# A change to a kernel

A Trainium2 kernel in raw Bass. Each change is traced through the code before it is run; then its result is given, and at the end why.

## The inputs

From the reference program:

~~~python
kernel_name = 'mk_flamingo_gated_d2_seqx_r8_62fad8'
~~~

The reference program's inputs, by name, type and shape:

~~~text
x: float32 [128, 64, 128]
ctx_1024: float32 [128, 64, 128]
mask_BxS2_bf0: bool [128, 64]
g_xattn: float32 [2]
g_ffn: float32 [2]
L0_xattn_Wq: float32 [128, 128]
L0_xattn_bq: float32 [128]
L0_xattn_Wk: float32 [128, 128]
L0_xattn_bk: float32 [128]
L0_xattn_Wv: float32 [128, 128]
L0_xattn_bv: float32 [128]
L0_xattn_Wo: float32 [128, 128]
L0_xattn_bo: float32 [128]
L0_ffn_W1: float32 [8, 128, 512]
L0_ffn_b1: float32 [8, 512]
L0_ffn_W2: float32 [8, 512, 128]
L0_ffn_b2: float32 [8, 128]
L0_ffn_Wr: float32 [128, 8]
L0_ffn_br: float32 [8]
L1_xattn_Wq: float32 [128, 128]
L1_xattn_bq: float32 [128]
L1_xattn_Wk: float32 [128, 128]
L1_xattn_bk: float32 [128]
L1_xattn_Wv: float32 [128, 128]
L1_xattn_bv: float32 [128]
L1_xattn_Wo: float32 [128, 128]
L1_xattn_bo: float32 [128]
L1_ffn_sim_matrix: float32 [128, 16]
L1_ffn_gates: float32 [16]
L1_ffn_q_proj: float32 [16, 128, 128]
L1_ffn_k_proj: float32 [16, 128, 128]
L1_ffn_v_proj: float32 [16, 128, 128]
L1_ffn_o_proj: float32 [16, 128, 128]
~~~

## The kernel

This version passes the check below. Parts that the changes do not touch are left out, as marked.

~~~python
from contextlib import ExitStack
import numpy as np
import concourse.bass as bass
from concourse import mybir
ALU = mybir.AluOpType
ACT = mybir.ActivationFunctionType
AX_X = mybir.AxisListType.X
F32 = mybir.dt.float32
F32R = mybir.dt.float32r
BF16 = mybir.dt.bfloat16
I32 = mybir.dt.int32
U32 = mybir.dt.uint32
U8 = mybir.dt.uint8
P = 128
SEQS, LEN, D = 128, 64, 128
N = SEQS * LEN
HEADS, HD = 16, 8
UNIT = 256
UNITS = N // UNIT
QUADS = 4
E0, F0 = 8, 512
E1 = 16
FJ = F0 // P
RING0 = 6
SCALED = 6
SPLIT = 2 * P
MAXIMA = (0, 1, 2, 3)
# ... lines 28 to 34 stand in the diff
ROWW = 2 * D + 1
CHUNK = 32
MASKED = -(2.0 ** 126)
EPS = 1e-5
SCALE = float(np.float32(1.0) / np.sqrt(np.float32(HD)))
SCALE_H = float(1.0 / np.sqrt(np.float32(D)))
VW = HD + 1
class Steps:
    def __init__(self, eng, sem, unit, per_unit):
        self.eng, self.sem, self.unit, self.per_unit, self.n = eng, sem, unit, per_unit, 0
    def free(self, ins):
        self.n += 1
        ins.then_inc(self.sem, 1)
    def wait(self, n=None):
        self.eng.wait_ge(self.sem, self.unit * self.per_unit + (self.n if n is None else n))
    def __call__(self, ins):
        self.free(ins)
        self.wait()
    def end(self):
        assert self.n == self.per_unit, (self.n, self.per_unit)
def bcast(ap, n, at):
    return ap.unsqueeze(at).broadcast_to(list(ap.shape[:at]) + [n] + list(ap.shape[at:]))
def by_dim(ap):
    return ap.rearrange("c (j r d) -> c j d r", j=QUADS, d=HD)
def flamingo(nc, a, out):
    ctx = ExitStack()
    with ctx:
        ctx.enter_context(nc.allow_non_contiguous_dma("small constant loads"))
        def sb(name, shape, dt=F32):
# ... lines 64 to 74 left out
        earlier = sb("earlier", [P, P], BF16)
# ... lines 76 to 141 left out
        xr = [sb(f"xr{b}", [P, 2, ROWW + 7]) for b in range(2)]
# ... lines 143 to 222 left out
        m1 = bank("m1")
# ... lines 224 to 228 left out
        names = ("vec_ln", "pool_ln", "xn_ready", "residual_ready",
                 "xc_in_psum", "xcT_ready", "qk_in_psum", "k_ready", "qk_ready", "keys_placed", "v_in_psum", "v_ready", "scores_in_psum",
                 "max_ready", "scores_ready", "exp_ready", "probT_in_psum", "probT_ready", "pv_in_psum",
# ... lines 232 to 234 left out
        only = ({"exp8_ready"}, {"pad_row_ready", "pool_pad"})
# ... lines 236 to 265 left out
        def exists(unit):
            return not isinstance(unit, int) or 0 <= unit < UNITS
        def wait(eng, semaphore, count):
            if not isinstance(count, int) or count > 0:
                eng.wait_ge(semaphore, count)
# ... lines 271 to 324 left out
        def slot_exists(sl):
            return not isinstance(sl, int) or 0 <= sl < SLOTS
        def zero_rows(eng, experts):
            eng.wait_ge(routed["zero"], 1)
            for pair in (experts[0:2], experts[2:4]):
                rows = [eng.value_load(padi[0:1, e:e + 1], min_val=0, max_val=E0 * REGION - P) for e in pair]
# ... lines 331 to 335 left out
        def _(sp):
# ... lines 337 to 341 left out
            def place_keys(v):
                q = s[1]
                sp.wait_ge(q["k_ready"], v + 1)
# ... lines 345 to 356 left out
            def body0(u, par):
                q = s[0]
                if exists(u + 3) and not (isinstance(u, int) and u < -1):
# ... lines 360 to 364 left out
                if isinstance(u, int):
# ... lines 366 to 438 left out
        def _(g):
# ... lines 440 to 521 left out
            def residual(layer, v, par):
                q = s[layer]
                if layer == 0 and isinstance(v, int) and v == 0:
# ... lines 525 to 541 left out
            def body0(u, par):
# ... lines 543 to 549 left out
                if exists(u - 2):
                    g.wait_ge(route["pos_ready"], u - 1)
                    apart(g)
                    for t in range(2):
                        g.indirect_dma_start(
                            out=sorted_in[:, :],
                            out_offset=bass.IndirectOffsetOnAxis(ap=posi[par][:, t:t + 1], axis=0),
                            in_=xr[par][:, t, 0:ROWW], in_offset=None,
                            bounds_check=E0 * REGION - 1, oob_is_err=True).then_inc(scattered[par], 16)
                if isinstance(u, int) and u == 0:
                    upper_consts()
                if isinstance(u, int) and u == 1:
# ... lines 562 to 659 left out
        def _(act):
# ... lines 661 to 664 left out
            act.dma_start(sgate[:, :], a["L1_ffn_gates"].partition_broadcast(P)).then_inc(load["scalar"], 16)
            act.wait_ge(load["scalar"], 48)
            act.activation(tg[:, :], graw[:, :], ACT.Tanh).then_inc(setup["scalar"], 1)
            act.activation(sgate[:, :], sgate[:, :], ACT.Exp, scale=-1.0).then_inc(setup["scalar"], 1)
            act.wait_ge(setup["first_steps"], 4)
            def copy_xcT(v, par):
                if exists(v):
                    q = s[0]
                    act.wait_ge(q["xc_in_psum"], v + 1)
                    wait(act, q["v_in_psum"], v - 1)
                    wait(act, ctx_stored[par], 8 * (v - par))
                    act.activation(xcT[par][:, :, :].rearrange("p a n -> p (a n)"), m0[:, :], ACT.Copy)\
                        .then_inc(q["xcT_ready"], 1)
            def copy_xT(v):
                if exists(v):
                    q = s[1]
                    act.wait_ge(q["xc_in_psum"], v + 1)
                    wait(act, q["qk_in_psum"], v - 1)
                    act.activation(xcT[v % 2][:, 0, :], m0[:, 0:256], ACT.Copy).then_inc(q["xcT_ready"], 1)
            def keys(layer, v):
                q = s[layer]
                if exists(v):
                    if v < 2:
                        act.wait_ge(f["first_keys"], v + 1)
                        wait(act, q["keys_placed"], 64 * v)
                    else:
                        act.wait_ge(q["qk_in_psum"], v + 1)
                        wait(act, q["keys_placed"], 64 * v)
# ... lines 693 to 704 stand in the diff
            def queries(layer, v):
                q = s[layer]
                if exists(v):
                    act.wait_ge(q["qk_in_psum"], v + 1)
                    wait(act, q["scores_in_psum"], 4 * v)
                    act.activation(qT[:, :], m1[:, 0:256], ACT.Identity,
                                   bias=bcol[:, 2 * layer:2 * layer + 1]).then_inc(q["qk_ready"], 1)
            def copy_v(q, v, par):
                if exists(v):
                    act.wait_ge(q["v_in_psum"], v + 1)
                    wait(act, q["pv_in_psum"], v - 1)
                    for half in range(2):
                        rows = slice(64 * half, 64 * half + 64)
                        ins = act.activation(
                            vb[par][rows, :, :, half, 0:HD],
                            m0[rows, 0:256].rearrange("p (s r d) -> p s r d", s=4, r=8),
                            ACT.Copy)
                    ins.then_inc(q["v_ready"], 1)
            def exp_quad(q, v, j):
                if exists(v):
                    act.wait_ge(q["scores_ready"], 4 * v + LOWER_SUBTRACTED.index(j) + 1)
                    wait(act, q["probT_in_psum"], 4 * v - 3 + j)
                    act.activation(prob[j][:, :, :, :].rearrange("p t r k -> p (t r k)"), s_bank[j][:, :],
                                   ACT.Exp, scale=SCALE).then_inc(q["exp_ready"], 1)
            def apply_norm(layer, v, par):
                q = s[layer]
                if exists(v):
                    act.wait_ge(q["pool_ln"], 4 * v + 4)
                    wait(act, q["xc_in_psum"], v)
                    for t in range(2):
                        ins = act.activation(xn[:, t, :], xin[par][:, t, :], ACT.Identity,
                                             bias=shift[:, 1, t:t + 1], scale=rstd[:, t:t + 1])
                    ins.then_inc(q["xn_ready"], 1)
            def apply_second_norm(layer, u, src, dst):
                q = s[layer]
                if exists(u):
                    act.wait_ge(q["pool_ln2"], 4 * u + 4)
                    wait(act, q["x1T_in_psum"], u)
                    for t in range(2):
                        ins = act.activation(dst(t), src(t), ACT.Identity, bias=shiftb[:, 1, t:t + 1],
                                             scale=rstdb[:, t:t + 1])
                    ins.then_inc(q["xn2_ready"], 1)
            def copy_pT(q, u, j):
                if exists(u):
                    act.wait_ge(q["probT_in_psum"], 4 * u + j + 1)
                    wait(act, q["pv_in_psum"], u)
                    act.activation(pT[j][:, :, :, :], tb[:, :].rearrange("p (r t n) -> p r t n", r=2, t=2),
                                   ACT.Copy).then_inc(q["probT_ready"], 1)
            def small_exp(w):
                if exists(w):
                    act.wait_ge(s[0]["logits_ready"], w + 1)
                    act.activation(ex[:, :, 0:E0], lg[:, :, 0:E0], ACT.Exp).then_inc(s[0]["exp8_ready"], 1)
            def copy_x1T(w):
                if exists(w):
                    act.wait_ge(s[0]["x1T_in_psum"], w + 1)
                    act.activation(x1T[:, :, :], m0[:, 0:256].rearrange("p (t n) -> p t n", t=2), ACT.Copy)\
# ... lines 761 to 780 stand in the diff
            act.wait_ge(setup["pad_in_psum"], 1)
            act.activation(pad_keys[:, :], tb[:, 0:SEQS], ACT.Copy).then_inc(setup["pad_keys"], 1)
            act.activation(warm[:, :], eps[:, :], ACT.Gelu)
            keys(1, 0)
            act.wait_ge(routed["table"], 1)
            def slot(sl, n, par, rnd):
                if slot_exists(sl + 1):
                    e = expert_of(act, sl + 1)
                    act.wait_ge(b["hT_in_psum"], sl + 2)
                    wait(act, b["y_in_psum"], sl)
                    for j in range(FJ):
                        cols = slice(P * j, P * j + P)
                        ins = act.activation(hT[1 - par][:, cols], s_bank[1 - par][:, cols], ACT.Gelu,
                                             bias=b1_cols[:, bass.ds(e * FJ + j, 1)])
                    ins.then_inc(b["hT_ready"], 1)
            def load_rows(rows, n):
                act.dma_start(proj_raw[:, rows, n, :],
                              a[f"L1_ffn_{'qkvo'[n]}_proj"][rows].rearrange("e c n -> c e n"))\
                    .then_inc(load["proj"], 16)
            def first_slots(sl, n, par, rnd):
                slot(sl, n, par, rnd)
                if isinstance(sl, int) and 0 <= sl < 4:
                    load_rows(slice(0, 2), sl)
            def load_proj(i, n):
                if n == 0:
                    act.wait_ge(load["proj"], i * 64)
                load_rows(bass.ds(i * 2, 2), n)
            slots(act, first_slots, load=load_proj)
            act.activation(warm[:, :], eps[:, :], ACT.Exp)
            def exp_bank(v, j):
                if exists(v):
                    q = s[1]
                    act.wait_ge(q["scores_ready"], 4 * v + SUBTRACTED.index(j) + 1)
                    wait(act, q["probT_in_psum"], 4 * v - 3 + j)
                    act.activation(prob[j][:, :, :, :].rearrange("p t r k -> p (t r k)"), s_bank[j][:, :],
                                   ACT.Exp, scale=SCALE).then_inc(q["exp_ready"], 1)
# ... lines 817 to 865 left out
            def body1(u):
# ... lines 867 to 871 left out
                apply_second_norm(1, u + 1, lambda t: x3[(u + 1) % 5][:, t, :], lambda t: hn[:, t, :])
# ... lines 873 to 875 left out
                queries(1, u + 3)
# ... lines 877 to 880 left out
                copy_pT(q, u + 2, 0)
# ... lines 882 to 885 left out
                copy_pT(q, u + 2, 1)
                copy_pT(q, u + 2, 2)
# ... lines 888 to 890 left out
                copy_pT(q, u + 2, 3)
# ... lines 892 to 908 left out
            queries(1, 0)
# ... lines 910 to 913 left out
            queries(1, 1)
            copy_pT(q, 0, 0)
            exp_bank(0, 2)
            copy_pT(q, 0, 1)
            exp_bank(0, 3)
            copy_pT(q, 0, 2)
            copy_pT(q, 0, 3)
# ... lines 921 to 924 left out
            copy_pT(q, 1, 0)
            exp_bank(1, 2)
            exp_bank(1, 3)
            copy_pT(q, 1, 1)
            apply_second_norm(1, 0, lambda t: x3[0][:, t, :], lambda t: hn[:, t, :])
            copy_pT(q, 1, 2)
            copy_hidden(0)
            copy_pT(q, 1, 3)
            queries(1, 2)
# ... lines 934 to 939 left out
        def _(v):
# ... lines 941 to 991 left out
            def first_rows(layer, w, par):
                q = s[layer]
                if exists(w):
                    v.wait_ge(x_loaded[layer][par], (8 + 8 * layer) * (w - par + 2))
                    wait(v, q["xn_ready"], w)
                    apart(v)
                    stats_rows(q["vec_ln"], xin[par], st6)
# ... lines 999 to 1001 left out
            def second_rows(layer, u, x):
                q = s[layer]
                if exists(u):
                    v.wait_ge(q["x_mid_ready"], u + 1)
                    wait(v, q["xn2_ready"], u)
                    if layer == 1:
                        wait(v, f["nrm_ready"], u)
                    apart(v)
                    stats_rows(q["vec_ln2"], x, st6b)
# ... lines 1011 to 1013 left out
            def max_quad(q, w, j):
                if exists(w):
                    v.wait_ge(q["scores_in_psum"], 4 * w + j + 1)
                    v.tensor_reduce(mx[:, j, :], s_bank[j][:, :].rearrange("p (a k) -> p a k", k=LEN), AX_X, ALU.max)\
                        .then_inc(q["max_ready"], 1)
            def turn_heads(q, u):
                if exists(u):
                    v.wait_ge(q["pv_in_psum"], u + 1)
                    v.transpose(turned[:, :, :, :].rearrange("p r b c -> p (r b c)"), po[:, :])\
                        .then_inc(q["vec_heads"], 1)
# ... lines 1024 to 1041 left out
            def normalise(q, u):
                turn_heads(q, u)
# ... lines 1044 to 1054 left out
            def router_logits(w):
                if exists(w):
                    v.wait_ge(s[0]["logits_in_psum"], w + 1)
                    v.tensor_tensor(lg[:, :, 0:E0], m1[:, 0:2 * E0].rearrange("p (t e) -> p t e", t=2),
                                    bcast(brb[:, :], 2, 1), ALU.add).then_inc(route["router_steps"], 1)
# ... lines 1060 to 1072 left out
            def router_onehot(w):
                if exists(w):
                    v.wait_ge(route["router_steps"], ROUTER * w + ROUTER)
                    v.tensor_tensor(onehot[:, :, :], iota[:, :, 0:E0], topi[:, :, 0:1].broadcast_to([P, 2, E0]),
                                    ALU.is_equal).then_inc(route["onehot_ready"], 1)
                    v.tensor_tensor(lg[:, :, 0:E0], lg[:, :, 0:E0], top[:, :, 0:1].broadcast_to([P, 2, E0]),
                                    ALU.subtract).then_inc(s[0]["logits_ready"], 1)
# ... lines 1080 to 1084 left out
            def router_rank(w):
                if exists(w):
                    v.wait_ge(route["rank_in_psum"], w + 1)
                    v.tensor_tensor(seen[:, 0, :], seen[:, 1, :], onehot[:, 1, :], ALU.add)\
                        .then_inc(route["rank_steps"], 1)
                    v.tensor_tensor(rank[:, :, :], m1[:, 0:2 * E0].rearrange("p (t e) -> p t e", t=2),
                                    bcast(region0[:, :], 2, 1), ALU.add).then_inc(route["rank_steps"], 1)
            def router_sum(w):
                if exists(w):
                    v.wait_ge(s[0]["exp8_ready"], w + 1)
                    v.tensor_reduce(den[:, :], ex[:, :, 0:E0], AX_X, ALU.add).then_inc(route["rank_steps"], 1)
            def router_select(w):
                if exists(w):
                    v.wait_ge(route["rank_steps"], RANK * w + 2)
                    v.tensor_tensor(rsel[:, :, :], rank[:, :, :], onehot[:, :, :], ALU.mult)\
                        .then_inc(route["rank_steps"], 1)
            def router_gate(w):
                if exists(w):
                    v.wait_ge(route["rank_steps"], RANK * w + 3)
                    v.reciprocal(gate[:, :], den[:, :]).then_inc(route["rank_steps"], 1)
            def router_row(w):
                if exists(w):
                    v.wait_ge(route["rank_steps"], RANK * w + 4)
                    v.tensor_reduce(posf[:, :], rsel[:, :, :], AX_X, ALU.add).then_inc(route["rank_steps"], 1)
            def router_place(w, par):
                if exists(w):
                    v.wait_ge(route["rank_steps"], RANK * w + 5)
                    v.tensor_scalar(xr[par][:, :, 2 * D], gate[:, :], tg[:, 2:3], None, ALU.mult)
                    v.wait_ge(route["rank_steps"], RANK * w + RANK)
                    v.tensor_copy(place[:, bass.ds(w, 1), :], posf[:, :].unsqueeze(1))
# ... lines 1115 to 1149 stand in the diff
            units(v, body0)
            v.wait_ge(setup["consts"], 3)
            v.wait_ge(routed["count_in_psum"], 1)
            v.tensor_tensor(padi[:, :], m1[:, 0:E0], row_no[:, :], ALU.add).then_inc(routed["zero"], 1)
            step = Steps(v, routed["vector"], 0, 0)
            step(v.tensor_scalar(tilesi[:, :], m1[:, 0:E0], P / 2 - 0.5, 1.0 / P, ALU.add, ALU.mult))
            own = slice(E0 // 2, E0 // 2 + E0)
            step(v.tensor_copy(tend[0][:, own], tilesi[:, :]))
            step.free(v.tensor_copy(tiles[:, :], tilesi[:, :]))
            for k, d in enumerate((1, 2, 4)):
                src, dst = tend[k % 2], tend[1 - k % 2]
                step(v.tensor_tensor(dst[:, own], src[:, own], src[:, E0 // 2 - d:E0 // 2 + E0 - d], ALU.add))
            ends = tend[1]
            step.free(v.tensor_scalar(move[:, :], tiles[:, 0:E0 - 1], -float(P), float(REGION), ALU.mult, ALU.add))
            step(v.tensor_scalar(at_slot[:, :], ends[:, E0 // 2 + E0 - 1:E0 // 2 + E0], -1.0, slot_no[:, :],
                                 ALU.add, ALU.min))
            step.free(v.tensor_scalar(full[:, :], ends[:, E0 // 2:E0 // 2 + E0 - 1], at_slot[:, :], None, ALU.is_le))
            step(v.scalar_tensor_tensor(out=moved[:, :], in0=ends[:, E0 // 2:E0 // 2 + E0 - 1], scalar=at_slot[:, :],
                                        in1=move[:, :], op0=ALU.is_le, op1=ALU.mult))
            step(v.tensor_reduce(shifted[:, :], moved[:, :], AX_X, ALU.add))
            step.free(v.tensor_reduce(slot_col[:, 0:1], full[:, :], AX_X, ALU.add))
            step(v.tensor_scalar(slot_col[:, 1:2], at_slot[:, :], float(P), shifted[:, :], ALU.mult, ALU.add))
            v.wait_ge(setup["table_in_psum"], 1)
            v.tensor_copy(slot_table[:, :, :], m0[0:1, 0:2 * P].rearrange("p (k n) -> p k n", k=2)[:, :, 0:SLOTS])\
                .then_inc(routed["table"], 1)
            v.wait_ge(setup["similarity_steps"], 2)
            v.tensor_copy(simq[:, :], po[:, 256:256 + E1]).then_inc(setup["similarity_steps"], 1)
            v.wait_ge(routed["table"], 1)
            v.wait_ge(load["moe"], 16 * (2 * E0 + 1))
# ... lines 1179 to 1185 left out
            def slot(sl, n, par, rnd):
# ... lines 1187 to 1197 left out
                if isinstance(sl, int) and 0 <= sl < RING0:
                    places_of(sl + 1)
                if isinstance(sl, int) and sl == WHOLE * RING0:
# ... lines 1201 to 1350 left out
            def body1(u):
# ... lines 1352 to 1354 left out
                if u == 0:
                    take(u, "q", 1)
                    add_residual(1, 1, 1, x3[1][:, :, :])
                    second_rows(1, 1, x3[1])
# ... lines 1359 to 1392 left out
                first_rows(1, u + 4, u % 2)
# ... lines 1394 to 1396 left out
                turn_heads(q, u + 2)
# ... lines 1398 to 1410 left out
                second_rows(1, u + 2, x3[(u + 2) % 5])
# ... lines 1412 to 1418 left out
            first_rows(1, 0, 0)
            first_join(1, 0)
            first_rows(1, 1, 1)
# ... lines 1422 to 1424 left out
            first_rows(1, 2, 0)
# ... lines 1426 to 1430 left out
            second_rows(1, 0, x3[0])
            second_join(1, 0)
            first_rows(1, 3, 1)
# ... lines 1434 to 1453 left out
        def _(pe):
# ... lines 1455 to 1460 left out
            def upper_weights():
                pe.wait_ge(load["late"], 16 * 13)
                for k in range(4):
                    ins = pe.transpose(tb[:, P * k:P * k + P], wraw[:, k, :], ident[:, :])
                ins.then_inc(setup["upper_steps"], 1)
            def output_bias():
                pe.wait_ge(setup["upper_steps"], 2)
                pe.transpose(po[:, 256:256 + E0 * FJ], b1_rows[:, :], ident[0:E0 * FJ, 0:E0 * FJ])
                for l in range(2):
                    ins = pe.matmul(po[:, P * l:P * l + P], bvb[:, l, :], wo[l][:, :], start=True, stop=True)
                ins.then_inc(setup["upper_steps"], 1)
            def since(*users):
                for unit, semaphore, count in users:
                    if exists(unit):
                        pe.wait_ge(semaphore, count)
                        return
            def transpose_in(layer, v, par):
                q = s[layer]
                if exists(v):
                    since((v - 1, q["v_ready"], v))
                    pe.wait_ge(ctx_loaded[layer][par], 8 * (v - par + 2))
                    pe.wait_ge(q["xn_ready"], v + 1)
                    for t in range(2):
                        pe.transpose(m0[:, P * t:P * t + P], xn[:, t, :], ident[:, :])
                    for t in range(2):
                        ins = pe.transpose(m0[:, P * (2 + t):P * (3 + t)], cin[par][:, t, :], ident[:, :])
                    ins.then_inc(q["xc_in_psum"], 1)
            def queries_keys(layer, v, par):
# ... lines 1489 to 1495 stand in the diff
                        since((v - 4, f["s1_ready"], v - 3), (v - 3, q["x_mid_ready"], v - 2),
                              (v - 1, q["qk_ready"], v))
                    pe.wait_ge(q["xcT_ready"], v + 1)
                    pe.matmul(m1[:, 0:256], wq[layer][:, :], xcT[par][:, 0, :], start=True, stop=True)
                    pe.matmul(m1[:, 256:512], wk[layer][:, :], xcT[par][:, 1, :], start=True, stop=True)\
                        .then_inc(q["qk_in_psum"], 1)
            def values(v, par):
                if exists(v):
                    since((v - 3, s[0]["x1T_ready"], v - 2), (v, s[0]["xcT_ready"], v + 1))
                    head_values(s[0], 0, par)
            def head_values(q, layer, par):
                by_head = wv[layer][:, :].rearrange("c (r h d) -> c h r d", h=2, d=HD)
                for seq in range(4):
                    for h in range(2):
                        for part in range(2):
                            row, key = 64 * h + 32 * part, LEN * seq + 32 * part
                            ins = pe.matmul(m0[row:row + 32, LEN * seq:LEN * seq + LEN],
                                            xcT[par][:, 1, key:key + 32], by_head[:, h, :, :],
                                            start=True, stop=True, skip_group_check=True)
                ins.then_inc(q["v_in_psum"], 1)
            def scores(layer, v, par):
# ... lines 1517 to 1523 stand in the diff
                                      late_keys[quad, :, :], start=True, stop=False, skip_group_check=True)
                    head_products(q, v)
            def head_products(q, v):
# ... lines 1527 to 1533 stand in the diff
                        for half in range(2):
                            own = slice(LEN * (2 * t + half), LEN * (2 * t + half) + LEN)
                            for j in range(QUADS):
                                quad = slice(32 * j, 32 * j + 32)
                                ins = pe.matmul(s_bank[j][64 * half:64 * half + 64, UNIT * t:UNIT * t + UNIT],
                                                qT[quad, own], kx[quad, :, own], start=False, stop=True,
                                                skip_group_check=True)
                                if (t, half) == (1, 1):
                                    ins.then_inc(q["scores_in_psum"], 1)
            def subtract_max(q, v, j):
                if exists(v):
                    pe.wait_ge(q["max_ready"], 4 * v + LOWER_MAXIMA.index(j) + 1)
                    pe.matmul(s_bank[j][:, :], minus_ident[:, :], bcast(mx[:, j, :], LEN, 2), start=False, stop=True,
                              skip_group_check=True).then_inc(q["scores_ready"], 1)
# ... lines 1548 to 1554 stand in the diff
                            col = P * (2 * t + r)
                            ins = pe.transpose(tb[:, col:col + P], prob[j][:, t, 2 * r:2 * r + 2, :], ident[:, :])
                    ins.then_inc(q["probT_in_psum"], 1)
            def weigh_values(q, u, par):
                if exists(u):
                    pe.wait_ge(q["probT_ready"], 4 * u + 4)
                    pe.wait_ge(q["v_ready"], u + 1)
                    wait(pe, q["heads_ready"], u)
                    for seq in range(4):
                        t, half = divmod(seq, 2)
                        for r in range(2):
                            for j in range(QUADS):
                                col = UNIT * r + LEN * seq
                                ins = pe.matmul(po[32 * j:32 * j + 2 * VW, col:col + LEN],
                                                vb[par][:, seq, 2 * j + r, :, :].rearrange("p h c -> p (h c)"),
                                                pT[j][:, t, r, 64 * half:64 * half + 64],
                                                start=True, stop=True, skip_group_check=True)
                    ins.then_inc(q["pv_in_psum"], 1)
            def output(layer, u):
                q = s[layer]
                if exists(u):
                    if layer == 0:
                        since((u - 1, route["router_steps"], 5 * (u - 1) + 1), (u + 2, q["qk_ready"], u + 3))
                    else:
                        since((u + 2, q["qk_ready"], u + 3), (u - 2, f["s1_ready"], u - 1))
                    pe.wait_ge(q["heads_ready"], u + 1)
                    for t in range(2):
                        ins = pe.matmul(m1[:, P * t:P * t + P], oT[:, t, :], wo[layer][:, :], start=True, stop=True)
                    ins.then_inc(q["y_in_psum"], 1)
            def normed_transpose(layer, w, src):
                q = s[layer]
                if exists(w):
                    since((w + 3, q["xcT_ready"], w + 4), (w + 2, q["v_ready"], w + 3), (w - 1, q["x1T_ready"], w))
                    pe.wait_ge(q["xn2_ready"], w + 1)
                    for t in range(2):
                        ins = pe.transpose(m0[:, P * t:P * t + P], src(t), ident[:, :])
                    ins.then_inc(q["x1T_in_psum"], 1)
            def router_logits(w):
                q = s[0]
                if exists(w):
                    since((w + 3, q["qk_ready"], w + 4), (w - 1, route["rank_steps"], 6 * w))
                    pe.wait_ge(q["x1T_ready"], w + 1)
                    for t in range(2):
                        ins = pe.matmul(m1[:, E0 * t:E0 * t + E0], x1T[:, t, :], wr[:, :], start=True, stop=True)
                    ins.then_inc(q["logits_in_psum"], 1)
            def router_rank(w):
                if exists(w):
                    since((w + 1, s[0]["x_mid_ready"], w + 2))
                    pe.wait_ge(route["onehot_ready"], 2 * w + 2)
                    for t in range(2):
                        pe.matmul(m1[:, E0 * t:E0 * t + E0], earlier[:, :], onehot[:, t, :], start=True, stop=False)
                        ins = pe.matmul(m1[:, E0 * t:E0 * t + E0], onesb[:, :], seen[:, t, :], start=False, stop=True)
                    ins.then_inc(route["rank_in_psum"], 1)
            def body0(u, par):
                q = s[0]
                if isinstance(u, int) and u == -1:
                    output_bias()
                    pe.wait_ge(setup["consts"], 2)
# ... lines 1613 to 1635 stand in the diff
            pe.wait_ge(route["pos_ready"], UNITS)
            pe.matmul(m1[:, 0:E0], onesb[:, :], seen[:, 0, :], start=True, stop=True)\
                .then_inc(routed["count_in_psum"], 1)
            pe.wait_ge(setup["consts"], 3)
            pe.transpose(tb[:, 0:SEQS], pad_rows[:, :, :].rearrange("s a k -> s (a k)"), ident[:, :])\
                .then_inc(setup["pad_in_psum"], 1)
            pe.wait_ge(setup["similarity_steps"], 1)
            pe.matmul(po[:, 256:256 + E1], onesf[:, :], simq[:, :], start=True, stop=True)\
                .then_inc(setup["similarity_steps"], 1)
            pe.wait_ge(routed["vector"], 13)
            for k in range(2):
                ins = pe.transpose(m0[0:1, P * k:P * k + P], slot_col[:, k:k + 1], ident[:, :])
            ins.then_inc(setup["table_in_psum"], 1)
            pe.wait_ge(ctx_loaded[1][0], 16)
            pe.matmul(m1[:, 256:512], wk[1][:, :], xcT[0][:, 1, :], start=True, stop=True).then_inc(f["first_keys"], 1)
            pe.wait_ge(routed["table"], 1)
            pe.wait_ge(load["moe"], 16 * (2 * E0 + 1))
            def slot(sl, n, par, rnd):
                if slot_exists(sl + 1):
                    wait(pe, b["hT_ready"], sl)
                    pe.wait_ge(b["w1_ready"], sl + 2)
                    pe.wait_ge(b["xT_ready"], sl + 2)
                    for j in range(FJ):
                        ins = pe.matmul(s_bank[1 - par][:, P * j:P * j + P], w1_slot[(n + 1) % 3][:, P * j:P * j + P],
                                        xsT[1 - par][:, :], start=True, stop=True)
                    ins.then_inc(b["hT_in_psum"], 1)
                if slot_exists(sl + 2):
                    nx = (n + 2) % RING0
                    pe.wait_ge(slot_loaded[nx], 16 * (rnd + (n + 2) // RING0 + 1))
# ... lines 1665 to 1678 left out
            def part(u, t, kind, k):
                v = u if kind == "q" else u - 1
                if exists(v):
# ... lines 1682 to 1687 left out
                    if kind == "q" and k < 2 and u == 0:
                        pe.wait_ge(s[1]["exp_ready"], 8)
# ... lines 1690 to 1699 left out
                    elif kind == "q" and k < 4:
                        if exists(u + 2):
                            pe.wait_ge(s[1]["exp_ready"], 4 * u + 8 + EXPS.index(2 * t + k % 2) + 1)
# ... lines 1703 to 1728 left out
            def token_transposes(v):
                if exists(v):
                    since((v + 2, s[1]["x_mid_ready"], v + 3), (v - 1, f["o1_ready"], v))
                    since((v + 3, s[1]["k_ready"], v + 4))
# ... lines 1733 to 1792 left out
            def upper_queries_keys(v):
                if exists(v):
                    since((v - 4, f["qk1_ready"], v - 3), (v - 2, s[1]["x_mid_ready"], v - 1), (v - 1, s[1]["k_ready"], v),
                          (v, s[1]["k_ready"], v + 1))
# ... lines 1797 to 1802 left out
            def upper_output(v):
                if exists(v):
                    since((v - 3, f["o1_ready"], v - 2), (v + 1, s[1]["k_ready"], v + 2), (v - 1, s[1]["x_mid_ready"], v))
# ... lines 1806 to 1809 left out
            def second_keys():
                pe.wait_ge(s[1]["k_ready"], 1)
                pe.wait_ge(ctx_loaded[1][1], 16)
                pe.matmul(m1[:, 256:512], wk[1][:, :], xcT[1][:, 1, :], start=True, stop=True).then_inc(f["first_keys"], 1)
            def upper_masks(u):
                v = u + 2
                if exists(v):
                    pe.wait_ge(s[1]["pad_row_ready"], v + 1)
                    wait(pe, s[1]["exp_ready"], 4 * v)
# ... lines 1819 to 1833 left out
            def subtract_bank(v, j):
                if exists(v):
                    pe.wait_ge(s[1]["max_ready"], 4 * v + MAXIMA.index(j) + 1)
                    pe.matmul(s_bank[j][:, :], minus_ident[:, :], bcast(mx[:, j, :], LEN, 2), start=False, stop=True,
                              skip_group_check=True).then_inc(s[1]["scores_ready"], 1)
            def upper_probs(v, j):
                if exists(v):
                    if j == 0 and exists(v - 2):
                        wait_used(pe, 0, v - 2, "q", 1)
                    pe.wait_ge(s[1]["exp_ready"], 4 * v + EXPS.index(j) + 1)
# ... lines 1844 to 1987 left out
~~~

## The check

Each version is built for the chip and then run in the instruction-level simulator with its race detector on. The run must end, and the outputs must be finite and agree with the reference within bounds. A version can fail by a data race, a semaphore race, a deadlock, NaN or inf, wrong values, a read of memory that it has not written, or a refusal by the build. The simulator fills memory that was never written with NaN and refuses most reads of bytes that still belong to an earlier tile.

## Change 1, to the kernel above

~~~diff
--- before.py
+++ after.py
@@ -28,7 +28,7 @@
 SUBTRACTED = (0, 1, 2, 3)
 EXPS = (0, 1, 2, 3)
 LOWER_MAXIMA = (0, 1, 3, 2)
-LOWER_SUBTRACTED = (0, 1, 2, 3)
+LOWER_SUBTRACTED = (0, 1, 3, 2)
 SLOTS = N // P + E0 - 1
 WHOLE = SLOTS // RING0 - 1
 REGION = N + (E0 + 2) * P
@@ -693,12 +693,12 @@
                         wait(act, q["scores_in_psum"], 4 * v)
                     act.activation(kT[:, :], m1[:, 256:512], ACT.Identity,
                                    bias=bcol[:, 2 * layer + 1:2 * layer + 2]).then_inc(q["k_ready"], 1)
-            def head_keys(v):
+            def head_keys(v, pair):
                 q = s[0]
                 if exists(v):
                     act.wait_ge(q["qk_in_psum"], v + 1)
                     wait(act, q["scores_in_psum"], 4 * v)
-                    for r in range(4):
+                    for r in (2 * pair, 2 * pair + 1):
                         ins = act.activation(kx[:, r, :], m1[:, 256:512], ACT.Identity,
                                              bias=head_bias[:, r:r + 1], scale=head_mask[:, r:r + 1])
                     ins.then_inc(q["k_ready"], 1)
@@ -761,20 +761,21 @@
                         .then_inc(s[0]["x1T_ready"], 1)
             def body0(u, par):
                 q = s[0]
+                exp_quad(q, u + 1, 0)
                 copy_pT(q, u, 3)
-                exp_quad(q, u + 1, 0)
                 apply_second_norm(0, u - 1, lambda t: xr[1 - par][:, t, 0:D], lambda t: xr[1 - par][:, t, D:2 * D])
+                head_keys(u + 2, 1)
+                head_keys(u + 2, 0)
+                queries(0, u + 2)
+                copy_x1T(u - 1)
                 exp_quad(q, u + 1, 1)
-                queries(0, u + 2)
-                head_keys(u + 2)
-                copy_x1T(u - 1)
-                exp_quad(q, u + 1, 2)
                 copy_pT(q, u + 1, 0)
                 exp_quad(q, u + 1, 3)
+                exp_quad(q, u + 1, 2)
                 copy_v(q, u + 2, par)
                 copy_pT(q, u + 1, 1)
+                small_exp(u - 1)
                 copy_pT(q, u + 1, 2)
-                small_exp(u - 1)
                 copy_xcT(u + 3, 1 - par)
             units(act, body0)
             zero_rows(act, range(4, E0))
@@ -1115,35 +1116,34 @@
                     v.tensor_copy(posi[par][:, :], posf[:, :]).then_inc(route["pos_ready"], 1)
             def body0(u, par):
                 q = s[0]
-                first_rows(0, u + 2, par)
                 first_join(0, u + 2)
                 turn_heads(q, u - 1)
                 invert_sums(q, u - 1)
                 divide_heads(q, u - 1)
+                router_logits(u - 2)
                 return_heads(q, u - 1)
-                router_logits(u - 2)
                 router_top(u - 2)
                 router_choice(u - 2)
+                router_onehot(u - 2)
                 if exists(u - 1):
                     wait(v, scattered[1 - par], 16 * (u - 2 + par))
                     add_residual(0, u - 1, 1 - par, xr[1 - par][:, :, 0:D])
-                router_onehot(u - 2)
                 router_seen(u - 2)
+                second_rows(0, u - 1, xr[1 - par])
                 max_quad(q, u + 1, 0)
-                second_rows(0, u - 1, xr[1 - par])
                 second_join(0, u - 1)
                 router_rank(u - 2)
                 router_sum(u - 2)
+                max_quad(q, u + 1, 1)
                 router_select(u - 2)
                 router_gate(u - 2)
                 router_row(u - 2)
-                max_quad(q, u + 1, 1)
+                router_place(u - 2, par)
                 max_quad(q, u + 1, 3)
-                router_place(u - 2, par)
+                first_rows(0, u + 3, 1 - par)
                 max_quad(q, u + 1, 2)
                 if isinstance(u, int) and u == -2:
                     upper_weights()
-                if isinstance(u, int) and u == -1:
                     output_bias()
                     v.tensor_tensor(simq[:, :], simm[:, :], simm[:, :], ALU.mult)\
                         .then_inc(setup["similarity_steps"], 1)
@@ -1489,7 +1489,7 @@
                 q = s[layer]
                 if exists(v):
                     if layer == 0:
-                        wait(pe, q["k_ready"], v)
+                        wait(pe, q["k_ready"], 2 * v)
                         since((v - 4, route["rank_steps"], 6 * (v - 4) + 2), (v - 3, q["x_mid_ready"], v - 2),
                               (v - 1, q["qk_ready"], v))
                     else:
@@ -1517,7 +1517,7 @@
                 q = s[layer]
                 if exists(v):
                     for j in range(QUADS):
-                        wait(pe, q["exp_ready"], 4 * v - 3 + j)
+                        wait(pe, q["exp_ready"], 4 * v - 3 + LOWER_SUBTRACTED.index(j))
                         quad = slice(32 * j, 32 * j + 32)
                         for half in range(2):
                             pe.matmul(s_bank[j][64 * half:64 * half + 64, :], early_rows[quad, half, :],
@@ -1527,7 +1527,7 @@
                 if exists(v):
                     pe.wait_ge(q["qk_ready"], v + 1)
                     if q is s[0]:
-                        pe.wait_ge(q["k_ready"], v + 1)
+                        pe.wait_ge(q["k_ready"], 2 * v + 2)
                     else:
                         pe.wait_ge(q["keys_placed"], 64 * (v + 1))
                     for t in range(2):
@@ -1548,7 +1548,7 @@
             def transpose_probs(q, u, j):
                 if exists(u):
                     if q is s[0]:
-                        pe.wait_ge(q["exp_ready"], 4 * u + j + 1)
+                        pe.wait_ge(q["exp_ready"], 4 * u + LOWER_SUBTRACTED.index(j) + 1)
                     wait(pe, q["probT_ready"], 4 * u + j)
                     for t in range(2):
                         for r in range(2):
@@ -1613,23 +1613,23 @@
                     pe.wait_ge(setup["zeroed"], 1)
                 if isinstance(u, int) and u == 0:
                     pe.wait_ge(setup["upper_steps"], 6)
-                output(0, u - 1)
                 scores(0, u + 1, 1 - par)
+                router_rank(u - 2)
                 transpose_probs(q, u, 2)
-                router_rank(u - 2)
                 transpose_in(0, u + 2, par)
+                subtract_max(q, u + 1, 0)
                 transpose_probs(q, u, 3)
-                subtract_max(q, u + 1, 0)
                 queries_keys(0, u + 2, par)
                 subtract_max(q, u + 1, 1)
                 weigh_values(q, u, par)
                 normed_transpose(0, u - 1, lambda t: xr[1 - par][:, t, D:2 * D])
+                subtract_max(q, u + 1, 3)
                 transpose_probs(q, u + 1, 0)
                 subtract_max(q, u + 1, 2)
-                subtract_max(q, u + 1, 3)
                 router_logits(u - 1)
                 values(u + 2, par)
                 transpose_probs(q, u + 1, 1)
+                output(0, u)
                 if isinstance(u, int) and u == -2:
                     upper_weights()
             units(pe, body0)
~~~

### Trace

1. Hunks in order.
- `LOWER_SUBTRACTED` becomes (0, 1, 3, 2): the index for `exp_ready` and `scores_ready` in layer 0, over `s_bank[j]` and `prob[j]`.
- ACT `head_keys(v, pair)`: two `kx` rows per call, one `k_ready` increment each.
- ACT `body0`: exp order 0, 1, 3, 2; exp 0 ahead of `copy_pT(q, u, 3)`; `head_keys` ahead of `queries` (bank m1); `small_exp` ahead of `copy_pT(q, u + 1, 2)`.
- DVE `body0`: `router_logits`, `router_onehot`, `second_rows`, `router_place` and the maxima move; `first_rows(0, u + 3, 1 - par)` sits near the end (st6, xin); `output_bias` and `simq` run at u == -2.
- PE waits: `2 * v` and `2 * v + 2` on `k_ready`; indexed waits in the mask part of `scores` and in `transpose_probs`.
- PE `body0`: `output(0, u)` at the end, `scores` first, `router_rank` and subtractions moved (m0, m1, tb, s_bank).

2. Do the k_ready counts fit? Unit v is served by two calls, so the total after it is 2v+2. `head_products` waits for 2v+2, and `queries_keys(v)` waits for 2v before overwriting m1[:,256:512]. Unit 0: the wait for 0 is skipped, then 2. Unit 17: 34, then 36. Unit 31: 62, then 64. Calls use pair 1 then pair 0, covering r = 2,3,0,1. Both wait for `scores_in_psum` at 4v, so the old `kx` has been read.

3. Does the permuted quad order agree everywhere? DVE gives maxima 0,1,3,2, matching `LOWER_MAXIMA`. PE subtracts 0,1,3,2. ACT's exp 3 waits for `scores_ready` 4v+3 and exp 2 for 4v+4, in the same order. `transpose_probs` waits 4u+1, 4u+2, 4u+4, 4u+3 for j = 0,1,2,3. Reuse of `s_bank[3]` needs 4(v-1)+3 = 4v-1, and `4 * v - 3 + 2` is that; bank 2 needs 4v, given by index 3. At v = 0 these are not positive and `wait` skips them. `prob[j]` is guarded by `probT_in_psum` 4v-3+j; transposes still run 0,1,2,3. Closed.

4. Can ACT's exp 0 ahead of `copy_pT(q, u, 3)` lock? At u = 10 ACT waits for `scores_ready` 45. PE before that subtraction: `scores(0, 11)`, `router_rank(8)`, `transpose_probs(q, 10, 2)`, `transpose_in(0, 12)`. The transpose needs `probT_ready` 42, from ACT body 9; `transpose_in` needs `v_ready` 12, also body 9. `transpose_probs(q, 10, 3)`, whose result the copy needs, comes after the subtraction and needs 43, from body 9. No cycle.

5. Can `small_exp` ahead of a pT copy lock? In ACT body 9 `small_exp(8)` waits for `logits_ready` 9, from `router_onehot(8)` in DVE body 10. DVE first needs `turn_heads` of unit 9 (PE body 9, `weigh_values`) and `router_logits(8)`, whose matmul in PE body 9 needs `x1T_ready` 9 and `qk_ready` 12. Both come earlier in ACT body 9. `copy_pT(q, 10, 1)` needs `transpose_probs(q, 10, 1)`, PE body 9. The following `copy_pT(q, 10, 2)` needs PE body 10 past `router_rank(8)`, itself needing `x_mid_ready` 10 and `onehot_ready` 18; DVE's `add_residual` of unit 9 uses `output(0, 9)`, end of PE body 9. No edge returns to the waiting copy.

6. Does moving `output` disturb m1? The old cyclic order was output(u-1), rank(u-2), queries_keys(u+2), logits(u-1). The new one is rank(u-2), queries_keys(u+2), logits(u-1), output(u): the same cycle. At u = 10 output waits for `router_steps` 46, DVE's read of logits 9 in body 11, and `heads_ready` 11, also body 11. DVE reaches both with PE work already issued: `pv_in_psum` 11 and `logits_in_psum` 10. At u = 0 it waits for `qk_ready` 3. Could ACT still read the upper half of bank m1? `head_keys` now precedes `queries` on ACT, a strict FIFO engine according to the Trainium skill's PSUM page, so the later increment covers that reader too. `router_rank(8)` waits for the residual read through `x_mid_ready`; `queries_keys(0, 12)` waits for `rank_steps` 50, the DVE rank read. At the tail, logits(30) with no unit 33 waits for `rank_steps` 180. Closed.

7. m0 keeps transpose_in, normed_transpose, values; their waits are unchanged. The tb copies still alternate with transposes by `probT_ready`. po is rewritten after `heads_ready` u, and vb[par] after `pv_in_psum` u+1.

8. Do the DVE router moves lose an operand? `router_onehot(w)` still follows `router_choice(w)` and waits for all ROUTER steps. Old `onehot` was read by PE before the previous body's `rank_in_psum` wait; old `lg` was read by ACT before `exp8_ready`. The rank increments remain rank and seen, den, rsel, gate, posf, giving +2, +3, +4, +5, +6. `max_quad` increments a different semaphore. `router_place` still waits +5 and RANK; its `xr[par]` belongs to unit u-2, and the scattered wait stands before `add_residual`.

9. Is `first_rows` for unit 0 lost? ACT's unchanged `copy_xcT(u + 3, 1 - par)` is its only layer 0 copy into `xcT` in `body0`, so `units` must include u = -3; there w = 0 with buffer 0. At u = -1, w = 2 uses buffer 0 and waits for 32; at u = 28, w = 31 uses buffer 1. `first_join(0, u + 2)` in the next body handles exactly the unit written.

10. Can the early `first_rows` lock? Compared with its old place at the next body's top, it now precedes only `max_quad(q, u + 1, 2)` and the setup branch. Its `xn_ready` u+3 concerns unit u+2, joined at this body's start. `router_place` and `add_residual` precede it too. Overwriting st6 waits for that xn. The x load and normalisation producers on SP and Pool are left out; whether either waits behind max 2 cannot be read. The printed path from max 2 leads to exp 2 and the next transposes, with nothing shown towards xin of unit u+3.

11. Does `output_bias` at u == -2 lock DVE? DVE then waits on PE's `output_bias`, first in PE body -1. PE must finish body -2: `transpose_in(0, 0)`, `queries_keys(0, 0)`, values and `upper_weights`. DVE's join for unit 0 and `first_rows` for unit 1 precede the branch. PE's wait for `upper_steps` 2 presumably meets DVE's `upper_weights`, still called first. PE waits for 6 at u == 0, before po is reused. The internal waits of the DVE helpers, and the one covering `simm`, are left out; no printed DVE wait separated the old place from the new for that load.

12. Weighing: all counts agree for first, middle and last units, and the shown wait graph has no cycle. The riskiest new access is PE's early `output(0, u)` write to m1, closed by `since((u - 1, route["router_steps"], 5 * (u - 1) + 1)` together with `queries` following `head_keys`. Remaining risk lies in unprinted SP and Pool waits around the early `first_rows`. The forecast is a pass.

Verdict before the run: it passes the check (chance of passing: 86 in 100).

### Result

The version passed the check. It also gave the right result on a Trainium2 chip.

## Why change 1 passed

A near version failed with a data race:

~~~text
PsumBankConflict: PSUM bank conflict (core 0): PE WRITE(m1) and the earlier Activation READ(m1) both use PSUM bank 1, partitions 0-31, and nothing orders them: the earlier instruction is Activation instruction #44 and engine PE is only synchronized with Activation instructions through #39.
Prior Instruction I-5759 : ACT Activation out=[dt.float32@kx_set+768:[[1024, 128], [1, 256]]] in=[dt.float32@m1_set+256:[[512, 128], [1, 256]], dt.float32@head_bias_set+3:[[4, 128], [1, 1]], dt.float32@head_mask_set+3:[[4, 128], [1, 1]], 0] func=ActivationFunctionType.Identity  update:S[k_ready_0]++1
[cut]
~~~

From that version to this one (the hunks that bear on the fault; 5 others are left out):

~~~diff
--- before.py
+++ after.py
@@ -694,10 +694,10 @@
                     act.activation(kT[:, :], m1[:, 256:512], ACT.Identity,
                                    bias=bcol[:, 2 * layer + 1:2 * layer + 2]).then_inc(q["k_ready"], 1)
-            def head_keys(v):
+            def head_keys(v, pair):
                 q = s[0]
                 if exists(v):
                     act.wait_ge(q["qk_in_psum"], v + 1)
                     wait(act, q["scores_in_psum"], 4 * v)
-                    for r in range(4):
+                    for r in (2 * pair, 2 * pair + 1):
                         ins = act.activation(kx[:, r, :], m1[:, 256:512], ACT.Identity,
                                              bias=head_bias[:, r:r + 1], scale=head_mask[:, r:r + 1])
@@ -762,8 +762,9 @@
             def body0(u, par):
                 q = s[0]
-                exp_quad(q, u + 1, 2)
+                exp_quad(q, u + 1, 0)
                 copy_pT(q, u, 3)
                 apply_second_norm(0, u - 1, lambda t: xr[1 - par][:, t, 0:D], lambda t: xr[1 - par][:, t, D:2 * D])
-                exp_quad(q, u + 1, 0)
+                head_keys(u + 2, 1)
+                head_keys(u + 2, 0)
                 queries(0, u + 2)
                 copy_x1T(u - 1)
@@ -771,7 +772,7 @@
                 copy_pT(q, u + 1, 0)
                 exp_quad(q, u + 1, 3)
-                head_keys(u + 2)
+                exp_quad(q, u + 1, 2)
+                copy_v(q, u + 2, par)
                 copy_pT(q, u + 1, 1)
-                copy_v(q, u + 2, par)
                 small_exp(u - 1)
                 copy_pT(q, u + 1, 2)
@@ -1613,21 +1614,21 @@
                 if isinstance(u, int) and u == 0:
                     pe.wait_ge(setup["upper_steps"], 6)
-                transpose_probs(q, u, 1)
-                output(0, u - 1)
                 scores(0, u + 1, 1 - par)
+                router_rank(u - 2)
                 transpose_probs(q, u, 2)
                 transpose_in(0, u + 2, par)
-                router_rank(u - 2)
-                subtract_max(q, u + 1, 2)
+                subtract_max(q, u + 1, 0)
                 transpose_probs(q, u, 3)
                 queries_keys(0, u + 2, par)
-                subtract_max(q, u + 1, 0)
+                subtract_max(q, u + 1, 1)
                 weigh_values(q, u, par)
                 normed_transpose(0, u - 1, lambda t: xr[1 - par][:, t, D:2 * D])
-                subtract_max(q, u + 1, 1)
+                subtract_max(q, u + 1, 3)
                 transpose_probs(q, u + 1, 0)
-                subtract_max(q, u + 1, 3)
+                subtract_max(q, u + 1, 2)
                 router_logits(u - 1)
                 values(u + 2, par)
+                transpose_probs(q, u + 1, 1)
+                output(0, u)
                 if isinstance(u, int) and u == -2:
                     upper_weights()
~~~

The easiest place to break was bank m1. `queries` and `head_keys` both read it on ACT, while PE `output(0, 0)` has no earlier router unit and takes `(u + 2, q["qk_ready"], u + 3)`, that is `qk_ready` 3.

That increment comes from `queries(0, 2)`. The version holds because both `head_keys(u + 2, ...)` calls stand before `queries(0, u + 2)`, so the same wait covers every ACT reader.

The near version had `head_keys(u + 2)` after `queries`, exp 1, `copy_pT(q, u + 1, 0)` and exp 3. The message names the read as the r = 3 `head_keys` activation (`kx_set+768`, `head_bias_set+3`), ACT #44. The PE write is likely `output(0, 0)`. Just before it, `transpose_probs(q, u, 1)` waits for the copy of quad 0, and from that copy to the r = 3 read there are five ACT instructions (exp 3, then four reads), which matches #39 and #44. `router_logits` used the same kind of `qk_ready` wait, so it was exposed too (not run).

The rule comes from the message and from the Trainium skill's PSUM page: two engines on one bank and quadrant need an order, even at disjoint columns.

The trace in hindsight. The forecast was right. Step 6 decided it: it asked whether ACT could still read the upper half of m1, gave `qk_ready` 3 for unit 0, and closed the question with `head_keys` ahead of `queries`. The recounts agree: 45, 42, 43, 46, 50 and 180, and `k_ready` 2v+2.

Step 10 rested on left-out SP and Pool waits. Step 11 rested on left-out helper waits, the unprinted cover of `simm` and a "presumably" about `upper_steps`. Step 9 inferred the u = -3 trip. The run and the correct chip result settle these doubts for this version.

To carry over. When PSUM readers are reordered on ACT, or a PE write to their bank moves, check which ACT instruction increments the semaphore that the write waits for. Every ACT reader of that bank and quadrant, at any columns, must come no later than it or be ordered with the write in another way, such as through another wait, including in the first unit where `since` falls to another clause.
